# A change to a kernel

A Trainium2 kernel in raw Bass. Each change is traced through the code before it is run; then its result is given, and at the end why.

## The inputs

From the reference program:

~~~python
kernel_name = 'mk_adaln_ffn_d1_seqx_r8_fa4d2c'
_drawn_inputs = setup_inputs
def setup_inputs(seed: int=0):
    np.random.seed(seed)
    _w = jnp.asarray
    def _rec_inputs():
        import jax
        import jax.numpy as jnp
        _rk = jax.random.key(seed)
        x = -0.000125 + 0.9999 * jax.random.normal(jax.random.fold_in(_rk, 1), (128, 32, 512), jnp.float32)
        _lenS = 32 - jax.random.randint(jax.random.fold_in(_rk, 7), (128,), 0, max(1, 32 // 4) + 1, jnp.int32)
        _lenS2 = 32 - jax.random.randint(jax.random.fold_in(_rk, 8), (128,), 0, max(1, 32 // 4) + 1, jnp.int32)
        cond_128 = 0.0061147 + 1.02565 * jax.random.normal(jax.random.fold_in(_rk, 11), (128, 128), jnp.float32)
        fside_S_0 = -0.022604 + 0.987366 * jax.random.normal(jax.random.fold_in(_rk, 12), (32,), jnp.float32)
        return (x, cond_128, fside_S_0)
    x, cond_128, fside_S_0 = _rec_inputs()
    def _L0_cond_setup():
        import jax, jax.numpy as jnp
        import numpy as np
        from jax import lax
        N, C_IN, L = (32, 32, 512)
        C_OUT, K, GROUPS = (32, 9, 4)
        C_DIM, PAD, STRIDE = (128, 4, 1)
        key = jax.random.key(seed)
        k1, k2, k3, k4, k5 = jax.random.split(key, 5)
        x = jax.random.normal(k1, (N, C_IN, L), dtype=jnp.float32)
        c = jax.random.normal(k2, (N, C_DIM), dtype=jnp.float32)
        weight = jax.random.normal(k3, (C_OUT, C_IN // GROUPS, K), dtype=jnp.float32)
        c_weight = jax.random.normal(k4, (C_OUT, C_DIM), dtype=jnp.float32)
        bias = jax.random.normal(k5, (C_OUT,), dtype=jnp.float32)
        return {'x': x, 'c': c, 'weight': weight, 'c_weight': c_weight, 'bias': bias}
    _L0_cond_all = _L0_cond_setup()
    _L0_cond_in = {k: v for k, v in _L0_cond_all.items() if k in ('weight', 'c_weight')}
    del _L0_cond_all
    def _L0_ffn_setup():
        import jax, jax.numpy as jnp
        import numpy as np
        D = 512
        F = 1376
        B, S = (4, 256)
        key = jax.random.key(seed)
        k_x, k_g, k_u, k_d = jax.random.split(key, 4)
        scale = 0.02
        return {'x': jax.random.normal(k_x, (B, S, D), dtype=jnp.float32), 'W_gate': jax.random.normal(k_g, (F, D), dtype=jnp.float32) * scale, 'W_up': jax.random.normal(k_u, (F, D), dtype=jnp.float32) * scale, 'W_down': jax.random.normal(k_d, (D, F), dtype=jnp.float32) * scale}
    _L0_ffn_all = _L0_ffn_setup()
    _L0_ffn_in = {k: v for k, v in _L0_ffn_all.items() if k in ('W_gate', 'W_up', 'W_down')}
    del _L0_ffn_all
    return {'x': x, 'cond_128': cond_128, 'fside_S_0': fside_S_0, 'L0_cond_weight': _L0_cond_in['weight'], 'L0_cond_c_weight': _L0_cond_in['c_weight'], 'L0_ffn_W_gate': _L0_ffn_in['W_gate'], 'L0_ffn_W_up': _L0_ffn_in['W_up'], 'L0_ffn_W_down': _L0_ffn_in['W_down']}
def setup_inputs(seed=0):
    import zlib
    import numpy as np
    out = dict(_drawn_inputs(seed))
    spreads = {}
    factors = {}
    for name, (base, spread) in spreads.items():
        noise = np.random.default_rng([zlib.crc32(name.encode()), seed]).standard_normal(out[name].shape)
        drawn = base * np.exp(spread * noise) if base else spread * noise
        out[name] = jnp.asarray(drawn.astype(out[name].dtype))
    for name, factor in factors.items():
        out[name] = (out[name] * factor).astype(out[name].dtype)
    return out
~~~

## The kernel

This version passes the check below. Parts that the changes do not touch are left out, as marked.

~~~python
from contextlib import ExitStack
import concourse.bass as bass
from concourse import mybir
F32 = mybir.dt.float32
F32R = mybir.dt.float32r
BF16 = mybir.dt.bfloat16
ALU = mybir.AluOpType
ACT = mybir.ActivationFunctionType
P = 128
def adaln_ffn(nc, x, cond, bias, conv_w, ctx_w, w_gate, w_up, w_down, out):
    N, CH, L = x.shape
    _, CG, TAPS = conv_w.shape
# ... lines 13 to 22 left out
    FC = -(-F // P)
# ... lines 24 to 26 left out
    QN = HALO + R
# ... lines 28 to 71 left out
    def is_made(s):
        return s < SAVED
    def made_in_slot(s):
        return len([n for n in range(s % NS, s + 1, NS) if is_made(n)])
    def loads_in_slot(s):
        return len([n for n in range(s % NS, s + 1, NS) if not is_made(n)])
    with ExitStack() as ctx:
        def sb(name, shape, dt=F32, stack=ctx):
            return stack.enter_context(nc.sbuf_tensor(name, shape, dt))
        def sem(name):
            return ctx.enter_context(nc.semaphore(name))
        saved = nc.dram_tensor("saved", [SAVED, P, TOK], F32, kind="Internal").ap()
        g_all = sb("g_all", [P, FC, 2, TOK])
        hc_hi = sb("hc_hi", [P, KINDS, 2, TOK], F32R)
        hc_lo = sb("hc_lo", [P, KINDS, 2, TOK], F32R)
        ring = sb("ring", [P, NS, TOK], F32R)
        with ExitStack() as early:
            x_gate = sb("x_gate", [P, KC, P], F32, early)
            t_all = sb("t_all", [P, 4, 2, P], F32, early)
            up1 = sb("up1", [P, TOK], F32R, early)
            reorder = sb("reorder", [P, P], F32, early)
        g_hi = sb("g_hi", [P, NG, TOK], F32R)
        g_lo = sb("g_lo", [P, NG, TOK], F32R)
        stage = sb("stage", [P, KC, CG, P])
        mix = sb("mix", [P, 5, TOK])
        w_nat = sb("w_nat", [P, NNAT, ROW])
        xt_hi = sb("xt_hi", [P, (2 * WB + 1) * P], F32R)
        xt_lo = sb("xt_lo", [P, (2 * WB + 1) * P], F32R)
        x_in = sb("x_in", [P, CG, HALO + P + HALO])
        x_turn = sb("x_turn", [P, 2 * WB * P])
        win = sb("win", [P, JJ, P])
        head = sb("head", [P, P])
        ctxb = sb("ctxb", [P, G, P])
        toep = sb("toep", [P, G, QN, CG])
        conv_t = sb("conv_t", [P, 4 * P], F32R)
        ident = sb("ident", [P, P])
        copy0, copy2, copy4, act_a, act_b = (mix[:, n, :] for n in range(5))
        x_blk = x_turn[:, 0:WB * P].rearrange("n (b r c) -> n b r c", b=WB, r=R)
        ta_hi, ta_lo, tb_hi, tb_lo = (conv_t[:, n * P:(n + 1) * P] for n in range(4))
        PAIRED = 1
        HALF = P // 2
        pair_even, pair_odd = conv_t[:, 0:P], conv_t[:, HALF:HALF + P]
        def paired(grp):
# ... lines 115 to 120 stand in the diff
            return w_nat[:, (f + 2) % NDOWN, 0:L].rearrange("d (q f) -> d q f", q=KC)
        x_first = g_all[:, 0:KC - 1, :, :].rearrange("p i a t -> p i (a t)").rearrange("p i (c l) -> p i c l", c=CG)
        win_first = g_all[:, 3:3 + KC, :, :].rearrange("p i a t -> p i (a t)").rearrange("p i (w n) -> p i w n", w=JJ)
        s_first = {K_S1: g_all[:, 7, :, :], K_S2: g_all[:, 8, :, :], K_S3: g_all[:, 10, :, :], K_S4: g_all[:, 9, :, :]}
        blk_first = copy0.rearrange("n (b r c) -> n b r c", b=WB, r=R)
        res = g_all[:, 8:10, :, :].rearrange("p a b t -> p (a b) t")
        ctx_w_rep = res[:, 0, :].rearrange("d (g p o) -> d g p o", g=G, p=R)
        cond_nat = res[:, 1, 0:P]
        cond_t = res[:, 1, P:2 * P]
        ctx_w_nat = res[0:CH, 1, 256:384]
        conv_w_t = res[0:CG * TAPS, 1, 384:384 + 3 * CH // 2].bitcast(BF16).rearrange("k (a o) -> k a o", a=3)
        conv_w_nat = res[0:CH, 1, 432:432 + CG * TAPS]
        conv_w_rest = res[0:CG * TAPS, 2, 160:160 + 2 * CH].rearrange("k (a o) -> k a o", a=2)
        ones = res[0:1, 2, 256:256 + P]
        bias_row = res[0:1, 2, 384:384 + G * CG]
        bias_rep = res[0:1, 3, :].rearrange("a (g m) -> a g m", g=G)
        SEL_W = QN + R - 1
        select_f32 = res[0:CG * TAPS, 2, 0:CG * SEL_W // 2]
        select = select_f32.bitcast(BF16).rearrange("k (s c) -> k s c", c=CG)
        banks = [ctx.enter_context(nc.psum_tensor(f"bank{n}", [P, TOK], F32)) for n in range(8)]
        chain_ps = (banks[0], banks[1])
        second_ps, third_ps = banks[2], banks[3]
        xt_ps, conv_ps, gate_ps, up_ps = banks[4:8]
        setup_a, setup_b = banks[1], banks[2]
        def ctx_bank(g):
            return up_ps if g == 0 else setup_a
        def acc(half, tt):
            return banks[4 + tt] if half == 0 else banks[tt]
        small_in = sem("small_in")
        ctx_in = sem("ctx_in")
        consts = sem("consts")
        setup_t = sem("setup_t")
        ctx_w_ready = sem("ctx_w_ready")
        cond_ready = sem("cond_ready")
        conv_w_ready = sem("conv_w_ready")
        ctx_mm = sem("ctx_mm")
        toep_mm = sem("toep_mm")
        bias_loaded = sem("bias_loaded")
        ctx_done = sem("ctx_done")
        toep_done = sem("toep_done")
        nat_loaded = [sem(f"nat_loaded{i}") for i in range(NNAT)]
        nat_wrapped = sem("nat_wrapped")
        x_blocked_first = sem("x_blocked_first")
# ... lines 164 to 201 left out
        up_a_done = sem("up_a_done")
# ... lines 203 to 266 left out
        def xt_bank(grp, k):
            return chain_ps[0] if grp == 0 and k % 2 == 1 else xt_ps
        def conv_bank(grp, k):
            return third_ps if grp == 0 and k % 2 == 0 else conv_ps
# ... lines 271 to 487 left out
        def _(pe):
# ... lines 489 to 492 left out
            def turn_ctx():
                pe.wait_ge(ctx_in, 2 * LD)
                pe.transpose(up_ps[:, 0:CH], ctx_w_nat, ident[0:CH, 0:CH])
                pe.transpose(gate_ps[:, 0:P], cond_nat, ident[:]).then_inc(ctx_mm, 1)
# ... lines 497 to 507 left out
            def toep_products():
                pe.wait_ge(conv_w_ready, 1)
                for q in range(QN):
                    bank, at = (setup_a, setup_b)[q // (QN // 2)], (q % (QN // 2)) * CH
                    first = QN - 1 - q
                    for n in range(3):
                        mm = pe.matmul(bank[:, at:at + CH], select[:, first:first + R, :], conv_w_t[:, n, :],
# ... lines 515 to 537 left out
            def conv_head(grp):
# ... lines 539 to 544 left out
                elif grp > 1:
                    pe.wait_ge(conv_out, CPG * grp)
                if paired(grp):
                    for n, v in enumerate(xt(grp)):
                        mm = pe.matmul(conv_ps[:, 0:P], pair_odd, v[:, 2 * WB * P:], start=n == 0, stop=n == 1)
                else:
                    for n, (t, v) in enumerate(terms(tb_hi, tb_lo, *xt(grp))):
                        mm = pe.matmul(conv_ps[:, 0:P], t[:], v[:, 0:P], start=n == 0, stop=n == 2)
                mm.then_inc(conv_done, 1)
            def paired_step(grp, k):
                pe.wait_ge(xt_lo_done, STEPS * grp + k + 1)
                pe.wait_ge(conv_out, CPG * grp + k + 1)
                for half, (bank, t) in enumerate(((conv_ps, pair_even), (xt_ps, pair_odd))):
                    for n, v in enumerate(xt(grp)):
                        mm = pe.matmul(bank[:], t, v[:, half * WB * P:(half + 1) * WB * P], start=n == 0, stop=n == 1)
                mm.then_inc(conv_done, 1)
            def conv_step(grp, k):
                bank = conv_bank(grp, k)
                if grp > 0 or k > 0:
                    pe.wait_ge(conv_out, CPG * grp + k + (grp > 0))
                at = xt_at(grp, k)
                for n, (t, v) in enumerate(terms(ta_hi, ta_lo, *xt(grp))):
                    pe.matmul(bank[:], t[:], v[:, at:at + WB * P], start=n == 0, stop=False)
                cols = (WB if k < STEPS - 1 else WB - 1) * P
                pe.wait_ge(xt_hi_done, STEPS * grp + min(k + 2, STEPS))
                pe.wait_ge(xt_lo_done, STEPS * grp + min(k + 2, STEPS))
                for n, (t, v) in enumerate(terms(tb_hi, tb_lo, *xt(grp))):
                    mm = pe.matmul(bank[:, 0:cols], t[:], v[:, at + P:at + P + cols], start=False, stop=n == 2)
                mm.then_inc(conv_done, 1)
            def turn_gate(f):
                w = width(f)
                pe.wait_ge(nat_wrapped, 2 * f + 1)
                if f > 0:
                    pe.wait_ge(gate_kept, f)
                for i in range(KC):
                    mm = pe.transpose(gate_ps[:, i * P:i * P + w], w_nat[0:w, 2 * f % NNAT, PAD + i * P:PAD + (i + 1) * P], ident[0:w, 0:w])
                mm.then_inc(gate_turned, 1)
            def turn_up(f):
                w = width(f)
                pe.wait_ge(nat_wrapped, 2 * f + 2)
                if f == 0:
                    pe.wait_ge(ctx_done, 1)
                if f > 0:
                    pe.wait_ge(t_done[T2], f)
# ... lines 589 to 596 stand in the diff
                if f == 0:
                    pe.wait_ge(gate_kept, FC)
                elif f == 1:
# ... lines 600 to 607 stand in the diff
            def product(g, f, kind):
                n, w, s = FC * g + f, width(f), product_at(g, f, kind)
                bank = (chain_ps[f % 2], second_ps, chain_ps[f % 2], third_ps, chain_ps[f % 2], chain_ps[f % 2], third_ps)[kind]
                if g == 0:
                    pe.wait_ge(w_made[kind], f + 1)
                else:
                    pe.wait_ge(slot_loaded[s % NS], LD * loads_in_slot(s))
                if kind == 0:
                    if f > 1:
                        pe.wait_ge(silu_b_done, n - 1)
                    elif g > 0:
                        pe.wait_ge(y_added, 2 * OB * (g - 1) + OB + f + 1)
                    elif f == 1:
                        pe.wait_ge(ctx_done, 2)
                elif kind == 1:
                    if n == 1:
                        pe.wait_ge(silu_a_done, 1)
                    elif f > 0:
                        pe.wait_ge(gate_a_done, n - 1)
                    else:
                        pe.wait_ge(y_added, 2 * OB * (g - 1) + OB + 3)
                elif kind == 2:
                    pe.wait_ge(copied0, n)
                elif kind == 3:
                    if n == 1:
                        pe.wait_ge(g_done[0], 1)
                    elif f > 0:
                        pe.wait_ge(up_a_done, n - 1)
                    else:
                        pe.wait_ge(y_added, 2 * OB * g)
                elif kind == 4:
                    pe.wait_ge(copied2, n)
                elif kind == 5:
                    pe.wait_ge(copied4, n)
                else:
                    pe.wait_ge(up_b_done, n)
                fresh = kind in (0, 1, 3)
                for q in range(2):
                    if f == (1 if g == 0 else 0):
                        pe.wait_ge(hc_done[kind], hc_count(g, q, kind))
                    for t, (wt, hv) in enumerate(terms(slot_w(s, 0, q, w), slot_w(s, 1, q, w), hc_hi[:, kind, q, :], hc_lo[:, kind, q, :])):
                        mm = pe.matmul(bank[0:w, :], wt, hv, start=fresh and q == 0 and t == 0, stop=q == 1 and t == 2,
                                       skip_group_check=not fresh)
                mm.then_inc(product_done[kind], 1)
            def plain(operand, weights, bank, start, done=None):
                w = width(0)
                for q in range(2):
# ... lines 655 to 659 left out
                    for t, (wt, hv) in enumerate(terms(w_hi, w_lo, hc_hi[:, operand, q, :], hc_lo[:, operand, q, :])):
                        mm = pe.matmul(bank[0:w, :], wt, hv, start=start and q == 0 and t == 0, stop=not start and q == 1 and t == 2)
                if done is not None:
                    mm.then_inc(done, 1)
            def first_half():
# ... lines 665 to 667 left out
                plain(RAW_A1, RAW_A1, second_ps, True)
                pe.wait_ge(w_made[K_S4], 1)
                plain(RAW_A1, None, third_ps, True, product_done[5])
                plain(RAW_B1, RAW_A1, chain_ps[0], True, product_done[0])
                plain(RAW_B1, None, conv_ps, True, product_done[4])
            def second_half():
                pe.wait_ge(w_made[RAW_A2], 1)
                plain(RAW_A2, RAW_A2, second_ps, False, product_done[2])
                plain(RAW_A2, K_S4, third_ps, False, product_done[3])
                plain(RAW_B2, RAW_A2, chain_ps[0], False, product_done[1])
                plain(RAW_B2, K_S4, conv_ps, False, product_done[6])
            def down(g, m):
# ... lines 680 to 696 left out
                elif f == 0:
# ... lines 698 to 739 left out
                    turn_gate(0)
                if k == 2:
                    turn_up(0)
            turn_gate(1)
            ctx_products(range(1, G))
            first_half()
            turn_up(1)
            second_half()
            product(0, 1, 0)
            turn_gate(2)
            for g in range(G):
                conv = g + 1 < G
                if g > 0:
                    product(g, 0, 0)
                for f in range(1 if g == 0 else 0, FC):
                    k = f - lag(g)
                    if conv and k == 1 and paired(g + 1):
                        conv_head(g + 1)
                    product(g, f, 1)
                    if g == 0 and f == 1:
                        turn_up(2)
                    if conv and k == 1 and not paired(g + 1):
                        conv_head(g + 1)
                    if g == 0 and k == 0:
                        reorder_toep()
                    if g == 0 and f == FC - 1:
                        turn_down(0)
                    product(g, f, 2)
                    if conv and 1 <= k <= STEPS and paired(g + 1):
                        paired_step(g + 1, k - 1)
                    product(g, f, 3)
                    if conv and 1 <= k <= STEPS and not paired(g + 1):
                        conv_step(g + 1, k - 1)
                    product(g, f, 4)
                    if g == 0 and f + 2 < FC:
                        turn_gate(f + 2)
                    if f + 1 < FC:
                        product(g, f + 1, 0)
                    else:
                        if g == 0:
                            turn_down(1)
                        down(g, 0)
                    product(g, f, 5)
                    if g == 0 and f + 2 < FC:
# ... lines 784 to 791 stand in the diff
            def hi(dst, src):
                return act.activation(dst, src, ACT.Copy)
            def split_toep(grp):
                if grp == 0:
                    act.wait_ge(toep_done, 2)
                else:
                    act.wait_ge(conv_done, CPG * grp)
                if grp == 1:
                    act.wait_ge(toep_mm, 2)
                    hi(toep[:, 1:G - 1, :, :], xt_ps[:, 0:(G - 2) * QN * CG].rearrange("p (g q o) -> p g q o", g=G - 2, o=CG))
                    hi(toep[:, G - 1, :, :], conv_ps[:, 0:QN * CG].rearrange("p (q o) -> p q o", o=CG)).then_inc(toep_done, 1)
                    act.wait_ge(toep_done, 3)
                if paired(grp):
                    for at in (0, P):
                        last = hi(conv_t[:, at:at + HALF], toep[:, grp:grp + 1, HALO:2 * HALO, :])
                    last.then_inc(t_hi_done, 1)
                    return
                hi(ta_hi[:], toep[:, grp:grp + 1, HALO:QN, :])
                hi(tb_hi[:, TB0:P], toep[:, grp:grp + 1, 0:HALO, :]).then_inc(t_hi_done, 1)
            def split_pairs(grp, k):
                act.wait_ge(conv_done, CPG * grp + (k + 1 if k > 0 else 0))
                act.wait_ge(x_turned, STEPS * grp + k + 1)
                last = hi(xt_hi[:, 0:2 * WB * P], x_turn[:])
                if k == 0:
                    last = hi(xt_hi[:, 2 * WB * P:], head[:])
                last.then_inc(xt_hi_done, 1)
            def split_x(grp, k):
                if grp > 0:
                    act.wait_ge(conv_done, CPG * grp + (k if k >= 2 else 0))
                act.wait_ge(x_turned, STEPS * grp + k + 1)
                at = xt_at(grp, k)
                last = hi(xt(grp)[0][:, at:at + WB * P], x_split_from(grp, k))
                if grp > 0 and k % 2 == 0 and k > 0:
                    last = hi(xt_hi[:, 2 * WB * P:], x_turn[:, 0:P])
                last.then_inc(xt_hi_done, 1)
            def take_slot(s):
                if s >= NS:
                    used, count = last_use(s - NS)
                    act.wait_ge(used, count)
                    act.wait_ge(slot_stored[s % NS], LD * made_in_slot(s - NS))
            def w_raw(f, kind, src):
                s = product_at(0, f, kind)
                take_slot(s)
                hi(slot_half(s, 0, width(f)), src).then_inc(w_hi_done, 1)
            def w_mixed(f, kind):
                s = product_at(0, f, kind)
                take_slot(s)
                act.wait_ge(t_done[T_OF[kind]], f + 1)
                hi(slot_half(s, 0, width(f)), t_all[:, T_OF[kind], :, 0:width(f)]).then_inc(w_hi_done, 1)
            def prepare(f, part):
                w = width(f)
                if part == 0:
                    act.wait_ge(gate_turned, f + 1)
                    if f > 0:
                        act.wait_ge(t_done[T1], f)
                        act.wait_ge(t_done[T4], f)
                    hi(x_gate[:, :, 0:w], gate_ps[:].rearrange("p (i f) -> p i f", i=KC)[:, :, 0:w]).then_inc(gate_kept, 1)
                    act.wait_ge(gate_kept, f + 1)
                    w_raw(f, RAW_A1, x_gate[:, 0:2, 0:w])
                    w_raw(f, RAW_A2, x_gate[:, 2:4, 0:w])
                elif part == 1:
                    act.wait_ge(up_turned, f + 1)
                    if f == 0:
                        hi(up1_half(0, w), up_ps[:].rearrange("p (i f) -> p i f", i=KC)[:, 0:2, 0:w])
                    w_raw(f, K_S4, up_ps[:].rearrange("p (i f) -> p i f", i=KC)[:, 2:4, 0:w])
                elif part == 2:
                    w_mixed(f, K_S1)
                    w_mixed(f, K_S2)
                else:
                    w_mixed(f, K_S3)
                    w_mixed(f, RAW_B2)
            def split_down(f):
                w = width(f)
# ... lines 865 to 871 stand in the diff
                    hi(ring[0:w, down_at(0, f, 0, 1) % NS, :], ring[0:w, down_at(0, f, 0, 0) % NS, :].bitcast(F32))
            def repeat_down_rest():
                act.wait_ge(down_rest_done, 1)
                slot = down_at(0, FC - 1, 0, 2) % NS
                made = ring[2 * ROWS_LEFT:3 * ROWS_LEFT, slot, :].bitcast(F32)
                for tt in (0, 1, 3):
                    last = hi(ring[tt * ROWS_LEFT:(tt + 1) * ROWS_LEFT, slot, :], made)
                last.then_inc(down_made, 1)
            def split_h(g, kind, q):
                src, dst = hc_source(g, kind, q), hc_part(hc_hi, kind, q)
                if kind in s_done:
                    act.wait_ge(s_done[kind], hc_count(g, q))
                else:
                    act.wait_ge(staged[2 * RAW_AT[kind][1] + q], STAGED * (g + 1))
                if g > 0:
                    act.wait_ge(product_done[kind], FC * g)
                elif kind >= K_S1:
                    act.wait_ge(conv_done, CPG)
                elif kind == K_S2:
                    act.wait_ge(product_done[4], 1)
                hi(dst, src).then_inc(hc_hi_done[kind], 1)
            def split_b1(q):
                act.wait_ge(staged[q], STAGED)
                hi(hc_part(hc_hi, RAW_B1, q), staged_at(1, 0, q)).then_inc(hc_hi_done[RAW_B1], 1)
            def first_silus():
                w = width(0)
                act.wait_ge(product_done[2], 1)
                act.activation(act_a[0:w], second_ps[0:w, :], ACT.Silu).then_inc(silu_a_done, 1)
                act.wait_ge(product_done[1], 1)
                act.activation(act_b[0:w], chain_ps[0][0:w, :], ACT.Silu).then_inc(silu_b_done, 1)
            def copy_chain(n, f, kind):
                done, to, copied = {0: (product_done[0], copy0, copied0), 2: (product_done[2], copy2, copied2),
                                    4: (product_done[4], copy4, copied4)}[kind]
                act.wait_ge(done, n + 1)
                if kind == 0:
                    if n > 1:
                        act.wait_ge(gate_a_done, n - 1)
                elif kind == 2:
                    act.wait_ge(g_done[0], n)
                else:
                    act.wait_ge(g_done[1], n)
                w = width(f)
                hi(to[0:w], chain_ps[f % 2][0:w, :]).then_inc(copied, 1)
# ... lines 915 to 918 left out
            def silu_b(n, f):
# ... lines 920 to 922 left out
                act.activation(act_b[0:w], chain_ps[f % 2][0:w, :], ACT.Silu).then_inc(silu_b_done, 1)
# ... lines 924 to 959 left out
            hi(cond_t, gate_ps[:, 0:P]).then_inc(cond_ready, 1)
# ... lines 961 to 987 left out
            copy_chain(1, 1, 0)
            for g in range(G):
                conv = g + 1 < G
                if g > 0:
                    copy_chain(FC * g, 0, 0)
                for f in range(1 if g == 0 else 0, FC):
                    n, k = FC * g + f, f - lag(g)
                    more = g == 0 and f + 1 < FC
                    last = f == FC - 1
                    beside = more and k >= 1
                    if more:
                        prepare(f + 1, 0)
                    if beside:
                        prepare(f + 1, 1)
                    if conv and k == 0:
                        split_toep(g + 1)
                    if conv and 0 <= k < STEPS and not paired(g + 1):
                        split_x(g + 1, k)
                    if last:
                        split_g(g, 0)
                        if g == 0:
                            split_down(0)
                    copy_chain(n, f, 2)
                    silu_a(n, f)
                    if conv and 0 <= k < STEPS and not beside:
                        split_pairs(g + 1, k)
                    if n == 1:
                        split_h(0, K_S4, 0)
                        split_h(0, K_S4, 1)
                    if last:
                        split_g(g, 1)
                    if more and not beside:
                        prepare(f + 1, 1)
                    if more:
                        prepare(f + 1, 2)
                    copy_chain(n, f, 4)
                    if conv and 0 <= k < STEPS and beside:
                        split_pairs(g + 1, k)
                    if more:
                        prepare(f + 1, 3)
                    if last and g == 0:
                        split_down(1)
                    if f + 1 < FC:
                        copy_chain(n + 1, f + 1, 0)
# ... lines 1032 to 1040 stand in the diff
                        split_h(g + 1, kind, 0)
                        split_h(g + 1, kind, 1)
        @block.vector
        def _(dve):
            def lo(dst, src, hi_part):
                return dve.tensor_tensor(dst, src, hi_part.bitcast(F32), ALU.subtract)
            def copy_ctx_w():
                dve.wait_ge(ctx_mm, 1)
                dve.tensor_copy(ctx_w_rep, up_ps[:, 0:CH].rearrange("d (g a o) -> d g a o", g=G, a=1)
                                .broadcast_to([P, G, R, CG])).then_inc(ctx_w_ready, 1)
            def split_conv_w():
                dve.wait_ge(setup_t, 1)
                for n in range(3):
                    rest = xt_ps[0:CG * TAPS, 0:CH] if n == 0 else conv_w_rest[:, n - 1, :]
                    last = dve.tensor_copy(conv_w_t[:, n, :], rest)
                    if n < 2:
                        last.then_inc(setup_t, 1)
                        dve.wait_ge(setup_t, 2 * n + 2)
                        dve.tensor_tensor(conv_w_rest[:, n, :], rest, conv_w_t[:, n, :], ALU.subtract).then_inc(setup_t, 1)
                        dve.wait_ge(setup_t, 2 * n + 3)
                last.then_inc(conv_w_ready, 1)
            def read_toep():
                dve.wait_ge(toep_mm, 1)
                q0 = QN // 2
                dve.tensor_copy(toep[:, :, q0:QN, :], setup_b[:, 0:q0 * CH].rearrange("p (q g o) -> p g q o", g=G, o=CG)
                                ).then_inc(toep_done, 1)
            def split_toep(grp):
                if grp == 0:
                    dve.wait_ge(toep_done, 2)
                dve.wait_ge(t_hi_done, grp + 1)
                t = [part[:].rearrange("p (q o) -> p q o", o=CG) for part in (ta_lo, ta_hi, tb_lo, tb_hi)]
                if grp == 0:
                    q0 = QN // 2
                    in_bank = [part[:, 0:q0 * CH].rearrange("p (q g o) -> p g q o", g=G, o=CG)[:, grp, :, :] for part in (setup_a, setup_b)]
                    lo(t[0][:, 0:q0 - HALO, :], in_bank[0][:, HALO:q0, :], t[1][:, 0:q0 - HALO, :])
                    lo(t[0][:, q0 - HALO:, :], in_bank[1][:, :, :], t[1][:, q0 - HALO:, :])
                    lo(t[2][:, R - HALO:, :], in_bank[0][:, 0:HALO, :], t[3][:, R - HALO:, :]).then_inc(t_lo_done, 1)
                elif paired(grp):
                    part = [conv_t[:, at:at + HALF].rearrange("p (q o) -> p q o", o=CG) for at in (0, HALF)]
                    lo(part[1], toep[:, grp, HALO:2 * HALO, :], part[0]).then_inc(t_lo_done, 1)
                else:
                    lo(t[0], toep[:, grp, HALO:QN, :], t[1])
                    lo(t[2][:, R - HALO:, :], toep[:, grp, 0:HALO, :], t[3][:, R - HALO:, :]).then_inc(t_lo_done, 1)
            def turn_x(grp, k):
# ... lines 1085 to 1097 left out
                    at = l0 + half * HALO
                    last = dve.transpose(x_turn[:, half * WB * P:(half + 1) * WB * P],
                                         x_in[:, :, at:at + WB * R].rearrange("p m (w r) -> p w m r", r=R))
                last.then_inc(x_turned, 1)
            def split_pairs(grp, k):
                dve.wait_ge(xt_hi_done, STEPS * grp + k + 1)
                last = lo(xt_lo[:, 0:2 * WB * P], x_turn[:], xt_hi[:, 0:2 * WB * P])
                if k == 0:
                    last = lo(xt_lo[:, 2 * WB * P:], head[:], xt_hi[:, 2 * WB * P:])
                last.then_inc(xt_lo_done, 1)
            def split_x(grp, k):
                dve.wait_ge(xt_hi_done, STEPS * grp + k + 1)
                at = xt_at(grp, k)
                last = lo(xt(grp)[1][:, at:at + WB * P], x_split_from(grp, k), xt(grp)[0][:, at:at + WB * P])
                if grp > 0 and k % 2 == 0 and k > 0:
                    last = lo(xt_lo[:, 2 * WB * P:], x_turn[:, 0:P], xt_hi[:, 2 * WB * P:])
                last.then_inc(xt_lo_done, 1)
            def w_lo(f, kind, src):
                s, w = product_at(0, f, kind), width(f)
                dve.wait_ge(w_hi_done, w_hi_count(f, kind))
                lo(slot_half(s, 1, w), src, slot_half(s, 0, w)).then_inc(w_made[kind], 1)
            def prepare(f, part):
                w = width(f)
                up = up_ps[:].rearrange("p (i f) -> p i f", i=KC)
                if part == 0:
                    w_lo(f, RAW_A1, x_gate[:, 0:2, 0:w])
                    w_lo(f, RAW_A2, x_gate[:, 2:4, 0:w])
                elif part == 1:
                    if f == 0:
                        dve.wait_ge(w_hi_done, w_hi_count(f, K_S4))
                        lo(up1_half(1, w), up[:, 0:2, 0:w], up1_half(0, w))
                    w_lo(f, K_S4, up[:, 2:4, 0:w])
                    if f > 3:
                        dve.wait_ge(w_made[K_S1], f)
                        dve.wait_ge(w_made[K_S2], f)
                    dve.tensor_tensor(t_all[:, T1, :, 0:w], up[:, 0:2, 0:w], x_gate[:, 0:2, 0:w], ALU.subtract).then_inc(t_done[T1], 1)
                    dve.wait_ge(t_done[T1], f + 1)
                    if f > 0:
                        dve.wait_ge(t_done[T4], f)
                    dve.tensor_tensor(t_all[:, T2, :, 0:w], up[:, 2:4, 0:w], t_all[:, T1, :, 0:w], ALU.subtract).then_inc(t_done[T2], 1)
                elif f < 3:
                    w_lo(f, K_S1, t_all[:, T1, :, 0:w])
                    w_lo(f, K_S2, t_all[:, T2, :, 0:w])
# ... lines 1141 to 1147 stand in the diff
                        to = slice(w, P) if part < 2 else rows
                        last = lo(ring[to, down_at(0, f, 0, part) % NS, :], bank[rows, :], ring[rows, down_at(0, f, 0, 0) % NS, :])
                        if part == 2:
                            last.then_inc(down_rest_done, 1)
                    last.then_inc(down_made, 1)
                    return
                lo(ring[0:w, down_at(0, f, 0, 1) % NS, :], bank[0:w, :], ring[0:w, down_at(0, f, 0, 0) % NS, :]).then_inc(down_made, 1)
            def read_head(grp):
                dve.wait_ge(ctx_done, 1 if grp == 0 else 2)
                dve.wait_ge(conv_done, CPG * grp + 1)
                if paired(grp):
                    rows = slice(HEAD0 - HALF, HALF)
                    dve.tensor_tensor(head[HEAD0:P, :], conv_ps[rows, 0:P], ctxb[rows, grp, :], ALU.add).then_inc(conv_lo_out, 1)
                    dve.wait_ge(conv_lo_out, (2 * STEPS + 2) * (grp - PAIRED) + 1)
                    dve.tensor_tensor(head[HEAD0:P, :], conv_ps[HEAD0:P, 0:P], head[HEAD0:P, :], ALU.add).then_inc(conv_out, 1)
                    return
                dve.tensor_tensor(head[HEAD0:P, :], conv_ps[HEAD0:P, 0:P], ctxb[HEAD0:P, grp, :],
                                  ALU.add).then_inc(conv_out, 1)
            def read_conv(grp, k):
                i = k // 2
                if k % 2 == 0 and grp > 0:
                    dve.wait_ge(staged[(i - 1) % KC], STAGED * (grp if i == 0 else grp + 1))
                dve.wait_ge(conv_done, CPG * grp + k + 2)
                to = windows(grp, i)
                w0, n = (k % 2) * WB, WB if k < STEPS - 1 else WB - 1
                last = dve.tensor_tensor(to[:, w0:w0 + n, :], conv_bank(grp, k)[:, 0:n * P].rearrange("p (w n) -> p w n", w=n),
                                         ctxb[:, grp:grp + 1, :].broadcast_to([P, n, P]), ALU.add)
                if k == STEPS - 1:
                    dve.tensor_tensor(to[0:HEAD0, JJ - 1, :], conv_bank(grp, k)[0:HEAD0, n * P:(n + 1) * P],
                                      ctxb[0:HEAD0, grp, :], ALU.add)
                    dve.wait_ge(conv_out, CPG * grp + 1)
                    last = dve.tensor_copy(to[HEAD0:P, JJ - 1, :], head[HEAD0:P, :])
                last.then_inc(conv_out, 1)
            def read_pairs(grp, k):
                i = k // 2
                if k % 2 == 0:
                    dve.wait_ge(staged[(i - 1) % KC], STAGED * (grp if i == 0 else grp + 1))
                dve.wait_ge(conv_done, CPG * grp + k + 2)
                lower, upper = slice(0, HALF), slice(HALF, P)
                halves = ((conv_ps, lower, upper), (xt_ps, upper, lower))
                w0 = k % 2 * WB
                to = [windows(grp, i)[mine, w0:w0 + WB, :] for _, mine, _ in halves]
                for n, (bank, mine, other) in enumerate(halves):
                    dve.tensor_tensor(to[n], bank[other, :].rearrange("p (w n) -> p w n", w=WB),
                                      ctxb[other, grp:grp + 1, :].broadcast_to([HALF, WB, P]), ALU.add).then_inc(conv_lo_out, 1)
                for n, (bank, mine, other) in enumerate(halves):
                    dve.wait_ge(conv_lo_out, (2 * STEPS + 2) * (grp - PAIRED) + 2 * k + n + 2)
                    last = dve.tensor_tensor(to[n], bank[mine, :].rearrange("p (w n) -> p w n", w=WB), to[n], ALU.add)
# ... lines 1196 to 1200 left out
            def mix_h_first(kind, q):
# ... lines 1202 to 1207 left out
                elif kind == K_S2:
# ... lines 1209 to 1214 left out
            def mix_h(g, kind, q):
# ... lines 1216 to 1220 left out
                elif kind == K_S3:
# ... lines 1222 to 1224 left out
                elif kind == K_S2:
# ... lines 1226 to 1238 left out
            def first_gated(half):
                w = width(0)
                up, act, silu, done = ((third_ps, act_a, silu_a_done, product_done[3]), (conv_ps, act_b, silu_b_done, product_done[6]))[half]
# ... lines 1242 to 1244 left out
            def gate_a(n, f):
# ... lines 1246 to 1249 left out
                dve.tensor_tensor(act_a[0:w], second_ps[0:w, :], copy0[0:w], ALU.add).then_inc(gate_a_done, 1)
            def up_b(n, f):
                dve.wait_ge(copied4, n)
                w = width(f)
                dve.tensor_tensor(copy4[0:w], third_ps[0:w, :], copy4[0:w], ALU.add).then_inc(up_b_done, 1)
            def up_a(n, f):
                dve.wait_ge(product_done[6], n + 1)
                w = width(f)
                dve.tensor_tensor(copy2[0:w], third_ps[0:w, :], copy2[0:w], ALU.add).then_inc(up_a_done, 1)
            def gated(n, f, half):
                w = width(f)
                if half == 0:
                    dve.wait_ge(up_a_done, n)
# ... lines 1263 to 1319 left out
            for g in range(G):
                conv = g + 1 < G
                for f in range(1 if g == 0 else 0, FC):
# ... lines 1323 to 1328 left out
                        read_head(g + 1)
                    gate_a(n, f)
                    if conv and k == 1 and not paired(g + 1):
                        read_head(g + 1)
                    beside = more and k >= 1
                    if more:
                        prepare(f + 1, 0)
                    if beside:
                        prepare(f + 1, 1)
                    if n == 1:
                        mix_h_first(K_S4, 0)
                        mix_h_first(K_S4, 1)
                    if conv and k == 0:
                        split_toep(g + 1)
                    if conv and 1 <= k <= STEPS and paired(g + 1):
                        read_pairs(g + 1, k - 1)
                    if beside:
                        prepare(f + 1, 2)
                        up_b(n, f)
                    if conv and 0 <= k < STEPS:
                        (split_pairs if paired(g + 1) else split_x)(g + 1, k)
                    if last:
                        split_g(g, 0)
                        if g == 0:
                            split_down(0)
                    if n == 1:
                        split_h(0, K_S4, 0)
                        split_h(0, K_S4, 1)
                    if last:
                        split_g(g, 1)
                    if more and not beside:
                        prepare(f + 1, 1)
                        prepare(f + 1, 2)
                    if conv and 1 <= k <= STEPS and not paired(g + 1):
                        read_conv(g + 1, k - 1)
                    if not beside:
                        up_b(n, f)
                    if last and g == 0:
                        split_down(1)
                    if conv and 0 <= k < STEPS - 1 and paired(g + 1):
                        turn_x(g + 1, k + 1)
                    up_a(n, f)
                    gated(n, f, 1)
# ... lines 1372 to 1379 stand in the diff
                            split_h(g + 1, kind, q)
                        elif step == "sum":
                            mix_h(g + 1, kind, q)
                    if g == 0 and m == FC + 2:
                        add_residual(g, 0)
                if g > 0:
                    add_residual(g, 0)
                add_residual(g, 1)
_INS = ["x", "cond_128", "fside_S_0", "L0_cond_weight", "L0_cond_c_weight", "L0_ffn_W_gate", "L0_ffn_W_up", "L0_ffn_W_down"]
def kernel(**inputs):
    import numpy as np
    import concourse.bacc as bacc
    from concourse.bass_utils import run_bass_kernel_spmd
    nc = bacc.Bacc("TRN2", target_bir_lowering=False, num_devices=1)
    arrays, args = {}, []
    for name in _INS:
        a = np.ascontiguousarray(inputs[name])
        arrays[f"in_{name}"] = a
        args.append(nc.dram_tensor(f"in_{name}", a.shape, mybir.dt.from_np(a.dtype), kind="ExternalInput").ap())
    args.append(nc.dram_tensor("out_y", inputs["x"].shape, F32, kind="ExternalOutput").ap())
    adaln_ffn(nc, *args)
    r = run_bass_kernel_spmd(nc, [arrays], core_ids=[0])
    return r.results[0]["out_y"]
~~~

## The check

Each version is built for the chip and then run in the instruction-level simulator with its race detector on. The run must end, and the outputs must be finite and agree with the reference within bounds. A version can fail by a data race, a semaphore race, a deadlock, NaN or inf, wrong values, a read of memory that it has not written, or a refusal by the build. The simulator fills memory that was never written with NaN and refuses most reads of bytes that still belong to an earlier tile. The race detector takes semaphore waits and drains, with what follows from them, as order. Queue order serves between TensorE's matmuls and transposes, except in the row-tile case below; on another engine it does not order a compute instruction's write after an earlier compute instruction's read, whatever the distance. It also counts as data races, when nothing orders them, two engines on one PSUM bank and 32-partition quadrant, reads included; two matmuls from different row tiles of one tiling mode into one bank and quadrant; and two Pool instructions in which different Q7 cores both read or both write the same 16 partitions, the cores being counted from each operand's start partition. A wait on an engine's compute instruction covers its earlier compute instructions. Most reads of SBUF or PSUM bytes last written under another tensor's name are refused, padding included.

## Change 1, to the kernel above

~~~diff
--- before.py
+++ after.py
@@ -115,6 +115,8 @@
             return grp >= PAIRED
         def down_count(f):
             return f + 1 if f < FC - 1 else FC + 1
+        def down_bank(f):
+            return gate_ps if f == 0 else third_ps if f == FC - 1 else (second_ps, chain_ps[1])[f % 2]
         def rows_left(half):
             return xt_hi[:, half * P:(half + 1) * P]
         def down_nat(f):
@@ -589,8 +591,6 @@
                 for i in range(KC):
                     mm = pe.transpose(up_ps[:, i * P:i * P + w], w_nat[0:w, (2 * f + 1) % NNAT, PAD + i * P:PAD + (i + 1) * P], ident[0:w, 0:w])
                 mm.then_inc(up_turned, 1)
-            def down_bank(f):
-                return gate_ps if f == 0 else (second_ps, chain_ps[1])[f % 2]
             def turn_down(f):
                 w = width(f)
                 pe.wait_ge(down_loaded[f % NDOWN], LD * (f // NDOWN + 1))
@@ -600,8 +600,10 @@
                     pe.wait_ge(silu_b_done, FC - 1)
                 elif f == 2:
                     pe.wait_ge(gate_a_done, FC - 1)
-                else:
+                elif f < FC - 1:
                     pe.wait_ge(down_made, f - 1)
+                else:
+                    pe.wait_ge(up_a_done, FC - 1)
                 for q in range(KC):
                     mm = pe.transpose(down_bank(f)[0:w, q * P:(q + 1) * P], down_nat(f)[:, q, 0:w], ident[:])
                 mm.then_inc(down_turned, 1)
@@ -784,8 +786,10 @@
                         turn_up(f + 2)
                     product(g, f, 6)
                 for m in range(1, UNITS):
-                    if g == 0 and m + 1 < FC:
+                    if g == 0 and m + 1 < FC - 1:
                         turn_down(m + 1)
+                    if g == 0 and m == FC - 3:
+                        turn_down(FC - 1)
                     down(g, m)
         @block.scalar
         def _(act):
@@ -865,7 +869,7 @@
                 act.wait_ge(down_turned, f + 1)
                 for part in parts(f):
                     take_slot(down_at(0, f, 0, part))
-                bank = gate_ps if f == 0 else (second_ps, chain_ps[1])[f % 2]
+                bank = down_bank(f)
                 hi(ring[0:w, down_at(0, f, 0, 0) % NS, :], bank[0:w, :]).then_inc(down_hi_done, 1)
                 if f == FC - 1:
                     act.wait_ge(down_hi_done, f + 1)
@@ -1032,9 +1036,10 @@
                     silu_b(n, f)
                 for m in range(2, UNITS):
                     split_g(g, m)
-                    if g == 0 and m < FC:
+                    if g == 0 and m < FC - 1:
                         split_down(m)
-                    if g == 0 and m == FC - 1:
+                    if g == 0 and m == FC - 2:
+                        split_down(FC - 1)
                         repeat_down_rest()
                     step, kind = ahead(g, m)
                     if step == "split":
@@ -1141,7 +1146,7 @@
             def split_down(f):
                 w = width(f)
                 dve.wait_ge(down_hi_done, f + 1)
-                bank = gate_ps if f == 0 else (second_ps, chain_ps[1])[f % 2]
+                bank = down_bank(f)
                 if f == FC - 1:
                     for part in (2, 0, 1):
                         rows = slice(part * ROWS_LEFT, (part + 1) * ROWS_LEFT)
@@ -1372,8 +1377,10 @@
                     gated(n, f, 0)
                 for m in range(2, UNITS):
                     split_g(g, m)
-                    if g == 0 and m < FC:
+                    if g == 0 and m < FC - 1:
                         split_down(m)
+                    if g == 0 and m == FC - 2:
+                        split_down(FC - 1)
                     step, kind = ahead(g, m)
                     for q in range(2):
                         if step == "split":
~~~

### Trace

1. The hunks in order.
 - (a) `down_bank(f)` moves to the outer scope and gives `third_ps` (banks[3]) for f = FC-1.
 - (b) The PE-local `down_bank` goes.
 - (c) In `turn_down`, `down_made >= f - 1` is kept for f from 3 to FC-2. f = FC-1 waits on `up_a_done >= FC - 1`.
 - (d) On PE, `turn_down(FC-1)` moves from before `down(0, FC-2)` to before `down(0, FC-3)`.
 - (e) ScalarE `split_down` takes its bank from `down_bank`.
 - (f) ScalarE `split_down(FC-1)` and `repeat_down_rest` move from m = FC-1 to m = FC-2.
 - (g) VectorE `split_down` takes its bank from `down_bank`.
 - (h) VectorE `split_down(FC-1)` moves from m = FC-1 to m = FC-2.

2. Constants. W_gate has F = 1376 rows, so `FC = -(-F // P)` is 11. The last chunk has 1376 - 1280 = 96 rows, leaving 32 rows. `down_count(9)` is 10 and `down_count(10)` is 12. The tables of `down_at`, `last_use`, NS and the DMA queue are not printed.

3. Names. `gate_ps`, `third_ps`, `second_ps` and `chain_ps` are assigned in the same enclosing function as `down_bank`, before any engine block calls it. `turn_down`, both `split_down` functions and the transposes therefore resolve it. For f = 0 the bank is banks[6], for f = 1..9 it alternates banks[1] and banks[2], and for f = 10 it is banks[3]. All three engines use one function, so none can pick the old bank.

4. PE order by hand. `turn_down(0)` and `turn_down(1)` stay where they were. At m = 1 the test `m + 1 < 10` gives `turn_down(2)`; at m = 5, `turn_down(6)`; at m = 8, `turn_down(9)` and then, since m == FC-3 = 8, `turn_down(10)`. At m = 9 the test reads 10 < 10, so nothing is turned twice. Eleven turns run in order, and `down_turned >= f + 1` on ScalarE still names the right one.

5. ScalarE and VectorE order. m = 2..9 run `split_down(2)` to `split_down(9)`; at m = 9 `split_down(10)` follows. At m = 10 neither test fires. Chunks 0 and 1 are still split in the f = 10 trip. Each chunk is split once on each engine, in order.

6. Is banks[3] free when `turn_down(10)` writes it? Its last product is `product(0, 10, 6)`, issued by PE before the m loop. Its readers are `up_b` and `up_a`, both on VectorE. `up_a(10, 10)` waits `product_done[6] >= 11` and then does `.then_inc(up_a_done, 1)`. The printed calls of `up_a` in g = 0 run for n = 1..10, and `gated(n, f, 0)` waits `up_a_done, n`, so the count equals n after `up_a(n)`. Value 10 is therefore exactly the last reader, and `up_b(10, 10)` sits earlier on VectorE in both the beside and not-beside arms. The write is ordered after the reads.

7. Does any other engine touch banks[3] then? `conv_bank` returns `third_ps` only for `grp == 0`. The group-1 convolution is paired and uses `conv_ps` and `xt_ps`. Apart from `split_down(10)`, which reads the turned chunk itself after `down_turned >= f + 1`, ScalarE's printed reads are of chain, second, gate, up, xt and conv banks. Half 0 of the down product accumulates in `banks[4 + tt]`, so `down(0, 8)` to `down(0, 10)` leave bank 3 alone. No collision is left on the printed lines.

8. When is banks[3] overwritten next? `acc(1, tt)` is `banks[tt]`, so half 1 starts in bank 3 too. That follows `down(0, 10)` on PE, which consumes chunk 10's weights. `down_count(10)` = 12 covers VectorE's last increment and the one from `repeat_down_rest`. VectorE's reads come after `down_hi_done >= 11`, hence after ScalarE's bank read. The wait inside `down` is among the omitted lines. Old chunk 10 sat in banks[2], also a half-1 bank, and the consumer's need of the weights is the same.

9. The dropped wait `down_made >= 9` for chunk 10 protected banks[2] from chunk 8's split. Chunk 10 no longer writes banks[2]. `turn_down(8)` still waits for 7 (splits 0..6) and `turn_down(9)` for 8 (splits 0..7), matching the previous chunk in each bank.

10. Can `down_made` be met by the wrong increment? VectorE adds 1 to 10 for chunks 0..9, in order. For chunk 10 VectorE adds one and ScalarE adds one after `down_rest_done`. That semaphore is raised by VectorE's part 2, later in its program than the increment for chunk 9, and a wait covers earlier instructions. Values up to 10 therefore belong to VectorE alone; 11 and 12 may come in either order, but the consumer needs 12.

11. Deadlock: PE blocks at `turn_down(10)` before `down(0, 8)`. `up_a(10)` precedes the VectorE m loop, so that wait is met. `down_loaded[10 % NDOWN]` needs the load, whose slot was last read by an earlier turn; every earlier turn is already issued. `turn_down(9)` needs split 7, which precedes.

12. ScalarE at m = 9 calls `take_slot` for the three parts of chunk 10. This needs the slots' former use, at the latest a down step through chunk 9 unless the ring were only a couple of slots deep. `down(0, 9)` needs `split_g(0, 9)` and `split_down(9)`, both placed before `split_down(10)` on both engines. Nothing held behind it, such as `split_g(0, 10)`, is needed by those steps. NS is not printed, but seven products per chunk share this ring.

13. `repeat_down_rest` now blocks ScalarE at m = 9 until VectorE's `down_rest_done`. VectorE reaches part 2 after `down_hi_done >= 11`, which ScalarE issued before. Between them VectorE waits on nothing that ScalarE issues later. The order of the "split" and "sum" steps of `ahead` is unchanged on both engines, so their handshakes keep their direction.

14. Are the ring bytes safe? ScalarE takes all `parts(10)` before its first write, and VectorE's `lo` writes to rows 96..127 of parts 0 and 1 and to part 2 follow `down_hi_done`. The earlier placement does not bypass those waits. `repeat_down_rest` reads rows 64..95 of part 2 after `down_rest_done`, so the bytes are written.

15. Legality and values. Transposes write `third_ps[0:96]` at the same shape as before, fp32, within one 2 KiB bank. Each read row in 0..95 has been written across all 512 columns by four q slices. Any accumulation bits they leave are cleared when half 1's first matmul starts its group, which the Trainium skill says a `first_mm` matmul does for the bank and the quadrants it writes.

16. Weighing: the riskiest new access is the transpose into banks[3], closed by `pe.wait_ge(up_a_done, FC - 1)` at `up_a(10)`. Next is the earlier slot taking, which depends only on earlier units. What remains is the unseen DMA order and the unseen waits of `down`. No fault stands on the printed lines; the forecast is a pass.

Verdict before the run: it passes the check (chance of passing: 88 in 100).

### Result

The version passed the check. It also gave the right result on a Trainium2 chip.

## Why change 1 passed

A near version deadlocked:

~~~text
DeadlockException: Deadlock detected!
simulate(): machine quiescent with 27 timeline(s) still parked — deadlock:
  core 0 I-1735: parked on SemWait { wait: SyncWait { sync_type: semaphore, id: 180, ant_name: Some("x_turned"), wait_mode: sem_ge_imm, wait_value: Some(22), wait_reg: None }, receive_overhead_ns: 35 }
  core 0 I-2968: parked on SemWait { wait: SyncWait { sync_type: semaphore, id: 225, ant_name: Some("up_a_done"), wait_mode: sem_ge_imm, wait_value: Some(11), wait_reg: None }, receive_overhead_ns: 29 }
[cut]
~~~

From that version to this one:

~~~diff
--- before.py
+++ after.py
@@ -604,5 +604,5 @@
                     pe.wait_ge(down_made, f - 1)
                 else:
-                    pe.wait_ge(up_a_done, FC)
+                    pe.wait_ge(up_a_done, FC - 1)
                 for q in range(KC):
                     mm = pe.transpose(down_bank(f)[0:w, q * P:(q + 1) * P], down_nat(f)[:, q, 0:w], ident[:])
~~~

The riskiest access is the last chunk's transpose, now into `third_ps`, which `up_b` and `up_a` have been reading on VectorE. Chunk 10 is turned ahead of `down(0, 8)`, after `product(0, 10, 6)` on the same engine. The line that keeps it right is `pe.wait_ge(up_a_done, FC - 1)`. With F = 1376, FC is 11. The g = 0 loop starts at f = 1, so `up_a` runs there for n = 1 to 10 and leaves the semaphore at 10. The tenth call waits `product_done[6]` at 11 and follows `up_b(10, 10)`, so value 10 covers the last readers of the bank.

The near version waited for FC, which is 11. The eleventh increment comes from `up_a(11, 0)` in g = 1, which needs `product_done[6]` at 12. That count comes from `product(1, 0, 6)`, later on TensorE's own queue than the waiting turn. TensorE would wait for its own future work. The message shows I-2968 parked on `up_a_done` at 11, likely this wait. I-1735, parked on `x_turned` at 22, is likely downstream; the cut message does not name its engine. The deciding rule comes from the code: a wait value must be reachable from increments that do not depend on instructions queued behind the wait.

The trace in hindsight. Step 6 decided it: the count after `up_a(n)` is n, so 10 is the last reader in g = 0. Step 11 placed that increment before the VectorE m loop, which closes the hang the near version met. Step 12 guessed the ring depth, since NS and `last_use` are not printed; steps 7 and 8 took the half used by each `down` call, and its waits, from a body left out. The passing run settles, for this schedule, step 12's slot doubt and step 16's doubt about the unseen DMA order and `down` waits: neither stopped the run or was reported as a race.

To carry over. When a buffer is handed to a bank with a different last reader, count that reader's increments up to the hand-over from its loop bounds, a skipped first trip included, and check that no counted increment needs work queued behind the new wait.
